# A change to a kernel

A Trainium2 kernel in raw Bass. Each change is traced through the code before it is run; then its result is given, and at the end why.

## The inputs

From the reference program:

~~~python
kernel_name = 'mk_flamingo_gated_d1_seqx_r4_57fc34'
~~~

The reference program's inputs, by name, type and shape:

~~~text
x: float32 [4, 512, 256]
ctx_2048: float32 [4, 512, 512]
mask_BxS2_ik0: int32 [4, 512]
g_xattn: float32 [1]
g_ffn: float32 [1]
L0_xattn_b: float32 [1]
L0_ffn_w_gate: int32 [768, 256]
L0_ffn_w_up: int32 [768, 256]
L0_ffn_w_down: int32 [256, 768]
~~~

## The kernel

This version passes the check below. Parts that the changes do not touch are left out, as marked.

~~~python
from contextlib import ExitStack
import concourse.bass as bass
from concourse import mybir
F32 = mybir.dt.float32
F16 = mybir.dt.float16
BF16 = mybir.dt.bfloat16
I32 = mybir.dt.int32
ALU = mybir.AluOpType
ACT = mybir.ActivationFunctionType
AX = mybir.AxisListType
P = 128
NH, DH = 8, 32
HG = P // DH
NG = NH // HG
NPART = 3
LN_EPS = 1e-5
MASK_STEP = -1e30
W_SCALE = 1.0 / 127.0
W_LIMIT = 2047.0
H_SHRINK = 1.0 / 8.0
SQUARES = 512
WARM_UP = 8
K_LIMIT = 60000.0
WIDE = "wide_"
class Plan:
    def __init__(self, common, branch, early_banks, banks, emptied_by):
        self.emptied_by = emptied_by
        self.nth, self.of_kind, self.fill, self.who, self.rank = {}, {}, {}, [], []
        self.banks, self.before, last = [], [], {}
        for place, step in enumerate(common + branch):
            kind = step[0].removeprefix(WIDE)
            assert step not in self.nth, step
            self.nth[step] = len(self.of_kind.setdefault(kind, []))
            self.of_kind[kind].append(step)
            engine = emptied_by_engine(kind, step)
            if engine is not None:
                n = self.fill[step] = len(self.who)
                choice = early_banks if place < len(common) else banks
                bank = choice[n % len(choice)]
                self.banks.append(bank)
                self.before.append(last.get(bank))
                last[bank] = n
                self.who.append(engine)
                self.rank.append(self.who.count(engine))
    def bank(self, step):
        return self.banks[self.fill[step]]
    def filled(self, step):
        return self.fill[step] + 1
    def emptied(self, step):
        n = self.fill[step]
        return self.emptied_by[self.who[n]], self.rank[n]
    def last_user(self, step):
        n = self.before[self.fill[step]]
        return None if n is None else (self.emptied_by[self.who[n]], self.rank[n])
    def early_users(self, bank):
        mine = [n for n, b in enumerate(self.banks) if b == bank]
        return [(self.emptied_by[who], max(self.rank[n] for n in mine if self.who[n] == who))
                for who in self.emptied_by if any(self.who[n] == who for n in mine)]
def emptied_by_engine(kind, step):
    if kind in ("mask_t", "k_stack", "flag_sum", "row_max", "attn_t", "k_block"):
        return "dve"
    if kind in ("mask_rows", "max_t", "q_wide", "n_t"):
        return "act"
    if kind == "q_stack":
        return "dve" if step[1] == 1 and step[2] % 2 else "act"
    if kind == "w_t":
        return "dve"
    if kind == "w_wide":
        return "act" if step[1] % 2 else "dve"
    return None
def narrow_steps(B, MT, NC):
    c, R = NC - 1, 2 * B
    queries = lambda h: [("q_stack", h // 2, 2 * (h % 2) + i) for i in range(2)]
    maxima = lambda h: [("row_max", h // 2, c, 2 * (h % 2) + i, g) for i in range(2) for g in range(NG)]
    sq = lambda i: ("squares", i)
    steps = [("stats", 1, 0), ("mask_t",), ("warm_up",), ("norm1", 0), ("high", 1, 0), ("low", 1, 0), ("k_parts", 0),
             ("mask_parts",), ("mask_rows",), ("dup", 0), ("stats", 1, 1), ("q_stack", 0, 0), ("k_stack", 0),
             ("norm1", 1), ("q_stack", 0, 1), ("high", 1, 1), ("low", 1, 1), *maxima(0)[:2], ("dup", 1),
             *maxima(0)[2:], sq(0), *queries(1), ("max_split", 0), ("max_t", 0), ("k_parts", 1), ("stats", 1, 2)]
    chores = [[sq(1)], [("w_cast", 0)], [sq(2), sq(3)], [("k_stack", 1)], [("w_t", 0)],
              [("w_cast", 1), ("w_t", 1), sq(4)],
              [sq(5), sq(6)], [("w_t", 2)], [sq(7), sq(8), ("w_t", 3)], [sq(9)], [("check",)],
              [("flag_sum",)],
              [("w_cast", 2)], [("w_t", 4)], [("w_t", 5)], [("k_parts", 2)], [("k_stack", 2)]]
    units = [(h, m) for h in range(R) for m in range(MT)]
    PER = MT
    LAG = 3
    steps, here = [], steps
    def put(ok, *what):
        steps.extend(what if ok else ())
    def unit(n):
        put(0 <= n < len(units), ("hidden", *units[n % len(units)]))
        put(0 <= n - 1 < len(units), ("h_split", *units[(n - 1) % len(units)]))
        put(0 <= n - LAG < len(units), ("down", *units[(n - LAG) % len(units)]))
        put(0 <= n - LAG < len(units) and (n - LAG) % MT == MT - 1, ("finish", (n - LAG) // MT))
    def product(n):
        put(0 <= n < len(units), ("product", *units[n % len(units)]))
    steps += here
    for r in range(R):
        n = (r - 3) * PER + PER // 2
        ahead, queued, done, normed = r + 1 < R, r + 2 < R, r >= 1, r >= 2
        mx = maxima(r + 1) if ahead else [None] * 4
        q = queries(r + 2) if queued else [None] * 2
        b, half = divmod(r, 2)
        pb, ph = divmod(r - 1, 2)
        def scores(i):
            put(True, ("scores", b, half, i // 2, c, i % 2))
        def chore():
            put(bool(chores), *(chores.pop(0) if chores else ()))
        scores(0)
        put(normed, ("norm2", r - 2))
        unit(n)
        chore()
        put(ahead, mx[0])
        product(n)
        put(done, ("weigh_o", pb, ph, 1, c), ("weigh_d", pb, ph, 0, c), ("weigh_d", pb, ph, 1, c),
            ("o_copy", pb, ph, 1))
        put(queued, ("norm1", r + 2), ("high", 1, r + 2))
        put(ahead, mx[1])
        unit(n + 1)
        chore()
        put(normed, ("high", 2, r - 2), ("low", 2, r - 2))
        scores(1)
        put(ahead, mx[2])
        product(n + 1)
        put(queued, ("low", 1, r + 2))
        unit(n + 2)
        chore()
        put(ahead, mx[3])
        put(normed, ("n_t", r - 2))
        put(done, ("attn_t", pb, 2 * ph))
        put(ahead, ("max_split", r + 1))
        scores(2)
# ... lines 134 to 147 left out
        chore()
        put(done, ("stats", 2, r - 1))
        unit(n + 5)
        put(queued, q[1])
        product(n + 5)
        put(r % 2 == 1 and r > 1 and b + 2 < B, ("k_parts", b + 2))
        put(r % 2 == 0 and r > 2 and b + 1 < B, ("k_stack", b + 1))
        put(r + 3 < R, ("stats", 1, r + 3))
        if r == 1:
            split = len(steps)
# ... lines 158 to 166 left out
    product(n + 2)
    put(True, ("stats", 2, h), ("n_t", h - 1))
    unit(n + 3)
    put(True, ("norm2", h))
# ... lines 171 to 181 left out
def wide_steps(B, MT, NC):
# ... lines 183 to 185 left out
    for b in range(B):
        steps += [("load", b)] + [(part, *w, 2 * b + h) for h in range(2) for part, w in (("stats", (1,)), ("norm1", ()))]
        steps += [("q_wide", b, g) for g in range(NG)] + [("mask_rows", b)]
        steps += [("k_block", b, c, g) for c in range(NC) for g in range(NG)]
# ... lines 190 to 199 left out
    for r in range(R):
        steps += [("stats", 2, r), ("norm2", r), ("n_t", r)]
        steps += [(kind, r, m) for m in range(MT) for kind in ("hidden", "product")]
        steps += [("down", r, m) for m in range(MT)] + [("finish", r)]
    return drain, [(WIDE + s[0], *s[1:]) for s in steps]
def flamingo_block_kernel(nc, x, ctx, mask, g_xattn, g_ffn, attn_b, w_gate, w_up, w_down, out):
    B, S, D = x.shape
    SK = ctx.shape[1]
    HID = w_gate.shape[0]
    QT, NC, MT, KD = S // P, SK // P, HID // P, D // P
    LAST = NC - 1
    NT, R, SH = B * QT, 2 * B, S // 2
    assert (NH * DH, ctx.shape[2], D, QT, NC) == (D, 2 * D, 256, 4, 4)
    Q_SCALE_SQ = 1.0 / DH
    stack = ExitStack()
    with stack:
        def sb(name, shape, dt):
            return stack.enter_context(nc.sbuf_tensor(name, shape, dt))
        def sem(name):
            return stack.enter_context(nc.semaphore(name))
        x_sb = sb("x_sb", [P, NT, D], F32)
        kv = sb("kv", [P, B, 2 * D], F32)
        kv_rest = sb("kv_rest", [P, LAST, 2 * D], F32)
        NLB = 4
# ... lines 224 to 229 left out
        NPB = 8
# ... lines 231 to 237 left out
        NHB = 4
# ... lines 239 to 254 left out
        y_scale = sb("y_scale", [P, 1], F32)
        stats = sb("stats", [P, 2, 6], F32)
        mv = sb("mv", [P, NLB, 2, 2], F32)
        var_eps = sb("var_eps", [P, NLB, 2], F32)
# ... lines 259 to 267 left out
        NSUMS = 3 * MT * D // SQUARES + 1
        square_sums = sb("square_sums", [P, NSUMS], F32)
        dump = sb("dump", [P, B, D], F32)
        NZERO = B * NC + NSUMS
        checks = sb("checks", [P, NZERO + B], F32)
        verdict = sb("verdict", [1, 4], F32)
        wide_flag = sb("wide_flag", [1, 1], I32)
# ... lines 275 to 291 left out
        ps = stack.enter_context(nc.psum_tensor("ps", [P, 8, 512], F32))
        WORK, SCORES, O_BANK, HID_BANKS, Y_BANK = (0, 1), (2, 3), 4, (5, 6), 7
        def bank32(n):
            return ps[:, n, :]
        def bank16(n):
            return ps[:, n, :].bitcast(F16)
        def bankb(n):
            return ps[:, n, :].bitcast(BF16)
        def sums_at(wide):
            return bank32(HID_BANKS[0])[:, 0:SH] if wide else bank32(O_BANK)[:, SH:2 * SH]
# ... lines 302 to 307 left out
        CONSTS = 12 + NPART
# ... lines 309 to 311 left out
        dve_done = sem("dve_done")
# ... lines 313 to 316 left out
        k_high, k_low = sem("k_high"), sem("k_low")
        var_ready, rstd_ready = sem("var_ready"), sem("rstd_ready")
        normed1, normed2 = sem("normed1"), sem("normed2")
        norm_high, norm_low, q_doubled = sem("norm_high"), sem("norm_low"), sem("q_doubled")
        w_cast, w_wide_cast = sem("w_cast"), sem("w_wide_cast")
        work_filled = sem("work_filled")
        emptied_by = {"dve": sem("work_emptied_dve"), "act": sem("work_emptied_act")}
        max_split = sem("max_split")
        scores_filled, exp_done = sem("scores_filled"), sem("exp_done")
        o_summed, weighed, o_copied = sem("o_summed"), sem("weighed"), sem("o_copied")
        x1_ready = sem("x1_ready")
        hid_filled, tanh_done, h_made = sem("hid_filled"), sem("tanh_done"), sem("h_made")
        h_high, h_low, down_done = sem("h_high"), sem("h_low"), sem("down_done")
        y_read = sem("y_read")
        stored = sem("stored")
        common, narrow = narrow_steps(B, MT, NC)
        drain, wide = wide_steps(B, MT, NC)
        plans = {is_wide: Plan(common, rest, WORK + HID_BANKS, WORK, emptied_by)
                 for is_wide, rest in ((False, narrow), (True, drain + wide))}
        branch = {False: narrow, True: drain + wide}
        def ln_slot(plan, kind, which, r):
            pre = WIDE if kind.startswith(WIDE) else ""
            return plan.nth[pre + "stats", which, r] % NLB
        def norm_before(plan, kind, which, r):
            pre = WIDE if kind.startswith(WIDE) else ""
            place = plan.nth[pre + "stats", which, r]
            return None if place < NLB else plan.of_kind["stats"][place - NLB]
        def wait_normed(eng, plan, stats_step):
            kind, which, r = stats_step
            step = (kind.replace("stats", f"norm{which}"), r)
            if step in plan.nth:
                eng.wait_ge(normed1 if which == 1 else normed2, plan.nth[step] + 1)
        def wait_norm_used(eng, plan, kind, which, r):
            before = norm_before(plan, kind, which, r)
            if before is None:
                return
            k, w, p = before
            if not k.startswith(WIDE):
                if ("low", w, p) in plan.nth:
                    eng.wait_ge(norm_low, plan.nth["low", w, p] + 1)
            elif w == 1:
                if (WIDE + "q_wide", p // 2, NG - 1) in plan.nth:
                    eng.wait_ge(work_filled, plan.filled((WIDE + "q_wide", p // 2, NG - 1)))
            else:
                eng.wait_ge(work_filled, plan.filled((WIDE + "n_t", p)))
        def norm_parts(plan, step):
            kind, which, r = step
            slot = ln_slot(plan, kind, which, r)
            if which == 2:
                n = r % 2
                return norm32[:, slot, :, :], norm16[:, n, 0, :, :], norm16[:, n, 1, :, :]
            full = norm32[:, slot, :, :].rearrange("p t (h d) -> p (t h) d", h=NH)
            return full, q_parts[:, r % NLB, :, 0, 0, :], q_parts[:, r % NLB, :, 0, 1, :]
        def key_parts(b):
            full = kv[:, b, 0:D].rearrange("p (h d) -> p h d", h=NH).unsqueeze(2).to_broadcast((P, NH, 2, DH))
            return full, k_parts[:, b % 2, :, 0, :, :], k_parts[:, b % 2, :, 1, :, :]
        def mask_blocks(step, table):
            blocks = table.rearrange("p (b c) k -> p b c k", c=NC)
            return blocks[:, :, LAST, :] if len(step) == 1 else blocks[:, step[1], :, :]
        def chunk_kv(b, c):
            return kv[:, b, :] if c == LAST else kv_rest[:, c, :]
        def q_stack_out(plan, step):
            _, b, qt = step
            return (q_stacks[:, b, :, qt * P:(qt + 1) * P],
                    bank16(plan.bank(step)).rearrange("p (h k) -> p h k", h=NH))
        def weights_out(plan, step):
            w, half = divmod(step[1], 2)
            got = bank16(plan.bank(step))[:, 0:MT * P].rearrange("p (m k) -> p m k", m=MT)
            if w < 2:
                return w_gu_t[:, w, half, :].rearrange("p (m k) -> p m k", m=MT), got
            return w_d_t[:, :, half * P:(half + 1) * P], got
        def wide_weights_out(plan, step):
            wh, part = divmod(step[1], 2)
            w, half = divmod(wh, 2)
            M2 = MT // 2
            got = bank32(plan.bank(step))[:, 0:M2 * P].rearrange("p (m k) -> p m k", m=M2)
            if w < 2:
                return (w_gu_t32[:, w, half, part * M2 * P:(part + 1) * M2 * P]
                        .rearrange("p (m k) -> p m k", m=M2), got)
            return w_d_t32[:, part * M2:(part + 1) * M2, half * P:(half + 1) * P], got
        block = stack.enter_context(nc.Block())
        def load_x(eng, r):
            eng.dma_start(x_sb[:, 2 * r:2 * r + 2, :],
                          x[r // 2, (r % 2) * SH:(r % 2 + 1) * SH, :].rearrange("(t p) d -> p t d", p=P)
                          ).then_inc(x_loaded[r], 16)
        def load_kv(eng, b):
            eng.dma_start(kv[:, b, :], ctx[b, LAST * P:SK, :]).then_inc(kv_loaded[b], 16)
        @block.sync
        def _(sp):
            load_x(sp, 0)
            for n, g in enumerate((g_xattn, g_ffn, attn_b)):
                sp.dma_start(gates[:, n:n + 1], g.partition_broadcast(P)).then_inc(gates_loaded, 16)
            load_x(sp, 1)
            load_kv(sp, 1)
            load_x(sp, 2)
            for i, w in ((0, w_gate), (1, w_up)):
                sp.dma_start(w_raw[:, i, :].rearrange("p (m d) -> p m d", d=D),
                             w.rearrange("(m p) d -> p m d", p=P)).then_inc(w_loaded[i], 16)
            load_x(sp, 3)
            sp.dma_start(w_raw[:, 2, :].rearrange("p (t h) -> p t h", h=HID),
                         w_down.rearrange("(t p) h -> p t h", p=P)).then_inc(w_loaded[2], 16)
            for b in range(2, B):
                load_kv(sp, b)
            for r in range(4, R):
                load_x(sp, r)
            def stores(is_wide):
                plan = plans[is_wide]
                for step in branch[is_wide]:
                    kind = step[0].removeprefix(WIDE)
                    if kind == "load":
                        b = step[1]
                        if b == 0:
                            sp.wait_ge(x1_ready, sum(s[0] == "attn_t" for s in common))
                            load_x(sp, 0)
                        if b >= 1:
                            used = plan.nth[WIDE + "weigh_d", b - 1, 1, NG - 1, NC - 1]
                            sp.wait_ge(weighed, used + 1)
                        sp.dma_start(kv_rest[:, :, :], ctx[b, 0:LAST * P, :].rearrange("(c p) d -> p c d", p=P)
                                     ).then_inc(kv_rest_loaded, 16)
                    elif kind == "finish":
                        r = step[1]
                        sp.wait_ge(y_read, r + 1)
                        sp.dma_start(out[r // 2, (r % 2) * SH:(r % 2 + 1) * SH, :].rearrange("(t p) d -> p t d", p=P),
                                     x_sb[:, 2 * r:2 * r + 2, :]).then_inc(stored, 16)
            sp.wait_ge(flag_ready, 1)
            flag = sp.value_load(wide_flag[0:1, 0:1], min_val=0, max_val=2)
            with sp.If(flag > 0):
                stores(True)
            with sp.Else():
                stores(False)
            sp.wait_ge(stored, 16 * R)
        @block.gpsimd
        def _(pool):
            for m in (ident32[:, :], ident16[:, :], identb[:, :], sum_cols[:, :, :]):
                pool.memset(m, 0.0).then_inc(pool_done, 1)
            pool.memset(neg_half[:, :], -0.5).then_inc(pool_done, 1)
            pool.memset(ones32[:, :], 1.0).then_inc(pool_done, 1)
            pool.memset(ones_b[:, :], 1.0).then_inc(pool_done, 1)
            pool.memset(head_rows[:, :], 0.0).then_inc(pool_done, 1)
            pool.wait_ge(pool_done, 8)
            for m in (ident32, ident16, identb):
                pool.affine_select(out=m[:, :], in_=m[:, :], compare_op=ALU.not_equal, fill=1.0, base=0,
                                   pattern=[[-1, P]], channel_multiplier=1).then_inc(pool_done, 1)
            pool.affine_select(out=sum_cols[:, :, :], in_=sum_cols[:, :, :], compare_op=ALU.not_equal, fill=1.0,
                               base=0, pattern=[[-1, NG], [1, DH]], channel_multiplier=0).then_inc(pool_done, 1)
            for part in range(NPART):
                if part:
                    pool.wait_ge(pool_done, 12 + part)
                pool.affine_select(out=head_rows[:, :], in_=head_rows[:, :], compare_op=ALU.not_equal, fill=1.0,
                                   base=-NH * part, pattern=[[-1, NH]], channel_multiplier=1).then_inc(pool_done, 1)
            def run(plan, steps):
                for step in steps:
                    kind = step[0].removeprefix(WIDE)
                    if kind == "stats":
                        place = plan.nth[step]
                        pool.wait_ge(var_ready, place + 1)
                        pool.tensor_tensor(rstd[:, place % NLB, :], var_eps[:, place % NLB, :], neg_half[:, :],
                                           ALU.pow).then_inc(rstd_ready, 1)
                    elif kind == "norm2":
                        r = step[1]
                        slot = ln_slot(plan, step[0], 2, r)
                        pre = step[0].replace("norm2", "stats")
                        pool.wait_ge(rstd_ready, plan.nth[pre, 2, r] + 1)
                        wait_norm_used(pool, plan, step[0], 2, r)
                        for i in range(2):
                            ins = pool.tensor_scalar(norm32[:, slot, i, :], x_sb[:, 2 * r + i, :],
                                                     neg_mean[:, slot, i:i + 1], rstd[:, slot, i:i + 1],
                                                     ALU.add, ALU.mult)
                        ins.then_inc(normed2, 1)
                    elif kind == "low":
                        pool.wait_ge(norm_high, plan.nth["high", step[1], step[2]] + 1)
                        full, high, low = norm_parts(plan, step)
                        pool.tensor_tensor(low, full, high, ALU.subtract).then_inc(norm_low, 1)
                    elif kind == "k_parts":
                        b = step[1]
                        pool.wait_ge(k_high, b + 1)
                        full, high, low = key_parts(b)
                        pool.tensor_tensor(low, full, high, ALU.subtract).then_inc(k_low, 1)
                    elif kind == "attn_t":
                        n = plan.nth[step]
                        t = step[1] * QT + step[2]
                        pool.wait_ge(*plan.emptied(step))
                        pool.tensor_tensor(x_sb[:, t, :], x_sb[:, t, :], attn[:, n % 2, :],
                                           ALU.add).then_inc(x1_ready, 1)
                    elif kind == "h_split":
                        _, r, m = step
                        n = r * MT + m
                        pool.wait_ge(h_high, n + 1)
                        pool.tensor_tensor(h16[:, r % 2, m, 1, :], h32[:, n % NHB, :], h16[:, r % 2, m, 0, :],
                                           ALU.subtract).then_inc(h_low, 1)
            run(plans[False], common)
            pool.wait_ge(flag_ready, 1)
            flag = pool.value_load(wide_flag[0:1, 0:1], min_val=0, max_val=2)
            with pool.If(flag > 0):
                run(plans[True], branch[True])
            with pool.Else():
                run(plans[False], narrow)
        @block.scalar
        def _(act):
            act.dma_start(mask_raw[:, :], mask.rearrange("b (c k) -> (b c) k", k=P)).then_inc(mask_loaded, 16)
            load_kv(act, 0)
            act.wait_ge(pool_done, CONSTS)
            act.activation(max_sel[:, :, :], head_rows[:, :].unsqueeze(2).to_broadcast((P, NH, P)), ACT.Copy
                           ).then_inc(selector_ready, 1)
            def run(plan, steps):
                for step in steps:
                    kind, is_wide = step[0].removeprefix(WIDE), step[0].startswith(WIDE)
                    if kind == "high":
                        _, which, r = step
                        wait_normed(act, plan, ("stats", which, r))
                        old = r - (NLB if which == 1 else 2)
                        if old >= 0:
                            act.wait_ge(work_filled, plan.filled(
                                ("q_stack", old // 2, 2 * (old % 2) + 1) if which == 1 else ("n_t", old)))
                        full, high, _ = norm_parts(plan, step)
                        act.activation(high, full, ACT.Copy).then_inc(norm_high, 1)
                        if step == ("high", 1, 1):
                            act.wait_ge(gates_loaded, 48)
                            act.activation(tanh_g[:, :], gates[:, 0:2], ACT.Tanh).then_inc(tanh_ready, 1)
                    elif kind == "mask_rows":
                        act.wait_ge(zeros_written, 1)
                        act.wait_ge(work_filled, plan.filled(step))
                        act.activation(mask_blocks(step, bias_rows)[0:NPART, :, :],
                                       bankb(plan.bank(step))[0:NPART, 0:4 * P].rearrange("p (c k) -> p c k", k=P),
# ... lines 541 to 548 left out
                    elif kind == "squares":
# ... lines 550 to 552 left out
                        if i < NSUMS - 1:
                            w, part = divmod(i, MT * D // SQUARES)
                            act.wait_ge(w_loaded[w], 16)
                            act.activation(dump[:, 0:SQUARES // D, :],
                                           w_raw[:, w, part * SQUARES:(part + 1) * SQUARES].rearrange(
                                               "p (m d) -> p m d", d=D), ACT.Square,
                                           accum_out=square_sums[:, i:i + 1]).then_inc(squares_summed, 1)
                        else:
                            for b in range(B):
                                act.wait_ge(kv_loaded[b], 16)
                            act.activation(dump[:, :, :], kv[:, :, 0:D], ACT.Square, scale=W_LIMIT / K_LIMIT,
                                           accum_out=square_sums[:, i:i + 1]).then_inc(squares_summed, 1)
                    elif kind == "q_wide":
                        act.wait_ge(work_filled, plan.filled(step))
# ... lines 567 to 626 left out
                    elif kind == "h_split":
                        _, r, m = step
                        n = r * MT + m
                        act.wait_ge(h_made, n + 1)
                        if r >= 2:
                            act.wait_ge(down_done, (r - 2) * MT + m + 1)
                        act.activation(h16[:, r % 2, m, 0, :], h32[:, n % NHB, :], ACT.Copy).then_inc(h_high, 1)
            run(plans[False], common)
            act.wait_ge(flag_ready, 1)
            flag = act.value_load(wide_flag[0:1, 0:1], min_val=0, max_val=2)
            with act.If(flag > 0):
                run(plans[True], branch[True])
            with act.Else():
                run(plans[False], narrow)
        @block.vector
        def _(dve):
            count = [0]
            def mine(ins):
                ins.then_inc(dve_done, 1)
                count[0] += 1
            def wait_mine():
                dve.wait_ge(dve_done, count[0])
            def mask_steps(step, plan):
                dve.wait_ge(mask_loaded, 16)
                dve.tensor_copy(mask_f[:, :], mask_raw[:, :]).then_inc(mask_cast, 1)
                dve.wait_ge(work_filled, plan.filled(step))
                dve.tensor_copy(mask_k[:, :], bank32(plan.bank(step))[:, 0:B * NC]).then_inc(emptied_by["dve"], 1)
                dve.wait_ge(*plan.emptied(step))
                mine(dve.tensor_scalar(key_bias[:, :], mask_k[:, :], -1.0, 1.0, ALU.mult, ALU.add))
                mine(dve.tensor_scalar(checks[:, 0:B * NC], mask_k[:, :], 0.0, None, ALU.not_equal))
                last = mask_k[:, :].rearrange("p (b c) -> p b c", c=NC)[:, :, LAST]
                mine(dve.tensor_scalar(checks[:, NZERO:NZERO + B], last, 1.0, None, ALU.is_ge))
                wait_mine()
                mine(dve.memset(checks[:, 0:B * NC].rearrange("p (b c) -> p b c", c=NC)[:, :, LAST], 0.0))
            def mask_parts_steps():
                wait_mine()
                dve.wait_ge(gates_loaded, 48)
                mine(dve.tensor_scalar(key_bias[:, :], key_bias[:, :], MASK_STEP, gates[:, 2:3], ALU.mult, ALU.add))
                wait_mine()
                dve.tensor_scalar(key_bias[:, :], key_bias[:, :], 3e38, -3e38, ALU.min, ALU.max
                                  ).then_inc(key_bias_ready, 1)
                dve.wait_ge(key_bias_ready, 1)
                mine(dve.tensor_copy(bias_parts[:, :, 0], key_bias[:, :]))
                wait_mine()
                mine(dve.tensor_tensor(rest[:, :], key_bias[:, :], bias_parts[:, :, 0], ALU.subtract))
                wait_mine()
                mine(dve.tensor_copy(bias_parts[:, :, 1], rest[:, :]))
                wait_mine()
                dve.tensor_tensor(bias_parts[:, :, 2], rest[:, :], bias_parts[:, :, 1], ALU.subtract
                                  ).then_inc(bias_split, 1)
            def run(plan, steps):
                for step in steps:
                    kind, is_wide = step[0].removeprefix(WIDE), step[0].startswith(WIDE)
                    if kind == "stats":
                        _, which, r = step
                        place = plan.nth[step]
                        slot = place % NLB
                        if which == 1:
                            dve.wait_ge(x_loaded[r], 32 if is_wide and r == 0 else 16)
                        else:
                            attn_t = (step[0].replace("stats", "attn_t"), r // 2, 2 * (r % 2) + 1)
                            dve.wait_ge(x1_ready, plan.nth[attn_t] + 1)
                        before = norm_before(plan, *step)
                        if before is not None:
                            wait_normed(dve, plan, before)
                        for i in range(2):
                            mine(dve.bn_stats(stats[:, i, :], x_sb[:, 2 * r + i, :]))
                        wait_mine()
                        for i in range(2):
                            mine(dve.bn_aggr(mv[:, slot, i, :], stats[:, i, :]))
                        wait_mine()
                        if which == 2:
                            dve.tensor_scalar(neg_mean[:, slot, :], mv[:, slot, :, 0], -1.0, None, ALU.mult)
                        dve.tensor_scalar(var_eps[:, slot, :], mv[:, slot, :, 1], LN_EPS,
                                          1.0 / Q_SCALE_SQ if which == 1 else 1.0, ALU.add, ALU.mult
                                          ).then_inc(var_ready, 1)
                    elif kind == "norm1":
                        r = step[1]
                        slot = ln_slot(plan, step[0], 1, r)
                        dve.wait_ge(rstd_ready, plan.nth[step[0].replace("norm1", "stats"), 1, r] + 1)
                        wait_norm_used(dve, plan, step[0], 1, r)
                        for i in range(2):
                            ins = dve.tensor_scalar(norm32[:, slot, i, :], x_sb[:, 2 * r + i, :],
                                                    mv[:, slot, i, 0:1], rstd[:, slot, i:i + 1],
                                                    ALU.subtract, ALU.mult)
                        ins.then_inc(normed1, 1)
                    elif kind == "dup":
                        r = step[1]
                        dve.wait_ge(norm_low, plan.nth["low", 1, r] + 1)
                        src, dst = (q_parts[:, r % NLB, :, a, :, :].rearrange("p h l d -> p h (l d)")
                                    for a in range(2))
                        dve.tensor_copy(dst, src).then_inc(q_doubled, 1)
                    elif kind == "mask_t":
                        mask_steps(step, plan)
                    elif kind == "mask_parts":
                        mask_parts_steps()
                    elif kind == "k_parts":
                        b = step[1]
                        dve.wait_ge(kv_loaded[b], 16)
                        full, high, _ = key_parts(b)
                        if b >= 2:
                            dve.wait_ge(work_filled, plan.filled(("k_stack", b - 2)))
                        dve.tensor_scalar(high, full, K_LIMIT, -K_LIMIT, ALU.min, ALU.max).then_inc(k_high, 1)
                    elif kind == "w_cast":
                        i = step[1]
                        dve.wait_ge(w_loaded[i], 16)
                        dve.tensor_scalar(w16[:, i, :], w_raw[:, i, :], W_LIMIT, -W_LIMIT, ALU.min, ALU.max
                                          ).then_inc(w_cast, 1)
                    elif kind == "check":
                        dve.wait_ge(squares_summed, NSUMS)
                        dve.tensor_scalar(checks[:, B * NC:NZERO], square_sums[:, :], W_LIMIT * W_LIMIT, None,
                                          ALU.is_gt).then_inc(checks_made, 1)
                    elif kind == "flag_sum":
                        dve.wait_ge(work_filled, plan.filled(step))
                        counts = bank32(plan.bank(step))
                        mine(dve.tensor_reduce(verdict[:, 0:1], counts[0:1, 0:NZERO], AX.X, ALU.add))
                        dve.tensor_reduce(verdict[:, 1:2], counts[0:1, NZERO:NZERO + B], AX.X, ALU.min
                                          ).then_inc(emptied_by["dve"], 1)
                        wait_mine()
                        dve.wait_ge(*plan.emptied(step))
                        mine(dve.scalar_tensor_tensor(out=verdict[:, 2:3], in0=verdict[:, 1:2], scalar=1.0,
                                                      in1=verdict[:, 0:1], op0=ALU.is_lt, op1=ALU.add))
                        wait_mine()
                        dve.tensor_scalar(wide_flag[:, :], verdict[:, 2:3], 1.0, None, ALU.min
                                          ).then_inc(flag_ready, 1)
                    elif kind == "q_stack" and emptied_by_engine(kind, step) == "dve":
                        dve.wait_ge(work_filled, plan.filled(step))
                        dve.tensor_copy(*q_stack_out(plan, step)).then_inc(emptied_by["dve"], 1)
                    elif kind == "k_stack":
                        dve.wait_ge(work_filled, plan.filled(step))
                        dve.tensor_copy(k_stacks[:, step[1], :, :],
                                        bank16(plan.bank(step)).rearrange("p (h k) -> p h k", h=NH)
                                        ).then_inc(emptied_by["dve"], 1)
                    elif kind in ("w_t", "w_wide"):
                        i = step[1]
                        if kind == "w_wide" and i % 4 == 0:
                            if i:
                                dve.wait_ge(work_filled, plan.filled((step[0], i - 1)))
                            dve.tensor_copy(w32, w_raw[:, i // 4, :]).then_inc(w_wide_cast, 1)
                        if emptied_by_engine(kind, step) == "dve":
                            dve.wait_ge(work_filled, plan.filled(step))
                            dst, src = weights_out(plan, step) if kind == "w_t" else wide_weights_out(plan, step)
                            dve.tensor_copy(dst, src).then_inc(emptied_by["dve"], 1)
                    elif kind == "k_block":
                        _, b, c, g = step
                        dve.wait_ge(work_filled, plan.filled(step))
                        for j in range(HG):
                            rows = slice(j * DH, (j + 1) * DH)
                            ins = dve.tensor_copy(k_blocks[rows, c, g * HG + j, :],
                                                  bank32(plan.bank(step))[rows, 0:P])
                        ins.then_inc(emptied_by["dve"], 1)
                    elif kind == "row_max":
                        _, b, c, qt, g = step
                        dve.wait_ge(work_filled, plan.filled(step))
                        n = plan.nth[step[0].replace("row_max", "max_split"), 2 * b + qt // 2]
                        if n >= 2 and qt % 2 == 0 and g == 0:
                            dve.wait_ge(max_split, n - 1)
                        if is_wide:
                            dst = max_c[:, qt, g * HG:(g + 1) * HG, c]
                        else:
                            dst = neg_max[:, qt, g * HG:(g + 1) * HG]
                        dve.tensor_reduce(dst, bank32(plan.bank(step)).rearrange("p (h k) -> p h k", h=HG),
                                          AX.X, ALU.max, negate=not is_wide).then_inc(emptied_by["dve"], 1)
                    elif kind == "max_split":
                        h, n = step[1], plan.nth[step]
                        b, qts = h // 2, slice(2 * (h % 2), 2 * (h % 2) + 2)
                        row_max = step[0].replace("max_split", "row_max")
                        dve.wait_ge(*plan.emptied((row_max, b, LAST, 2 * (h % 2) + 1, NG - 1)))
                        if n >= 2:
                            before = plan.of_kind["max_t"][n - 2]
                            dve.wait_ge(work_filled, plan.filled(before))
                        if n == 0:
                            dve.wait_ge(zeros_written, 1)
                        if is_wide:
                            mine(dve.tensor_reduce(neg_max[:, qts, :], max_c[:, qts, :, :], AX.X, ALU.max,
                                                   negate=True))
                            wait_mine()
                        mine(dve.tensor_copy(max_parts[:, qts, 0, :], neg_max[:, qts, :]))
                        wait_mine()
                        mine(dve.tensor_tensor(max_rest[:, qts, :], neg_max[:, qts, :], max_parts[:, qts, 0, :],
                                               ALU.subtract))
                        wait_mine()
                        mine(dve.tensor_copy(max_parts[:, qts, 1, :], max_rest[:, qts, :]))
                        wait_mine()
                        dve.tensor_tensor(max_parts[:, qts, 2, :], max_rest[:, qts, :], max_parts[:, qts, 1, :],
                                          ALU.subtract).then_inc(max_split, 1)
                    elif kind == "attn_t":
                        n = plan.nth[step]
                        got = bank32(plan.bank(step))
                        dve.wait_ge(work_filled, plan.filled(step))
                        if n == 0:
                            dve.wait_ge(tanh_ready, 1)
                        if n >= 2:
                            dve.wait_ge(x1_ready, n - 1)
                        sums = got[:, NG * P:(NG + 1) * P].rearrange("p (j d) -> p d j", d=DH)[:, 0:NG, :]
                        mine(dve.reciprocal(recip[:, n % 2, :].rearrange("p (g j) -> p g j", g=NG), sums))
                        wait_mine()
                        dve.scalar_tensor_tensor(
                            out=attn[:, n % 2, :].rearrange("p (h d) -> p h d", d=DH),
                            in0=got[:, 0:NG * P].rearrange("p (h d) -> p h d", d=DH), scalar=tanh_g[:, 0:1],
                            in1=recip[:, n % 2, :].unsqueeze(2).to_broadcast((P, NH, DH)),
                            op0=ALU.mult, op1=ALU.mult).then_inc(emptied_by["dve"], 1)
                    elif kind == "product":
                        _, r, m = step
                        n = r * MT + m
                        got = bank32(HID_BANKS[n % 2])
                        dve.wait_ge(tanh_done, n + 1)
                        mine(dve.scalar_tensor_tensor(out=gated[:, n % 2, :], in0=tanh_h[:, n % 2, :], scalar=1.0,
                                                      in1=got[:, 0:SH], op0=ALU.add, op1=ALU.mult))
                        wait_mine()
                        if is_wide:
                            dst = h_wide[:, r % 2, m, :]
                            if r >= 2:
                                dve.wait_ge(down_done, (r - 2) * MT + m + 1)
                        else:
                            dst = h32[:, n % NHB, :]
                            if n >= NHB:
                                dve.wait_ge(h_low, n - NHB + 1)
                        dve.scalar_tensor_tensor(out=dst, in0=got[:, SH:2 * SH],
                                                 scalar=0.5 * W_SCALE * W_SCALE * H_SHRINK, in1=gated[:, n % 2, :],
                                                 op0=ALU.mult, op1=ALU.mult).then_inc(h_made, 1)
# ... lines 848 to 859 left out
            dve.wait_ge(tanh_ready, 1)
            mine(dve.tensor_scalar(y_scale[:, :], tanh_g[:, 1:2], W_SCALE / H_SHRINK, None, ALU.mult))
            wait_mine()
            dve.wait_ge(flag_ready, 1)
# ... lines 864 to 878 left out
        def _(pe):
            pe.wait_ge(pool_done, CONSTS)
            def open_work(plan, step):
                last = plan.last_user(step)
                if last is not None:
                    pe.wait_ge(*last)
                return plan.bank(step)
            def run(plan, steps):
                for step in steps:
# ... lines 888 to 898 left out
                    elif kind == "flag_sum":
                        n = open_work(plan, step)
                        pe.wait_ge(checks_made, 1)
                        pe.matmul(bank32(n)[0:1, 0:NZERO + B], ones32[:, 0:1], checks[:, :], start=True, stop=True
                                  ).then_inc(work_filled, 1)
                    elif kind == "mask_rows":
# ... lines 905 to 1128 left out
_INS = ['x', 'ctx_2048', 'mask_BxS2_ik0', 'g_xattn', 'g_ffn', 'L0_xattn_b', 'L0_ffn_w_gate', 'L0_ffn_w_up',
        'L0_ffn_w_down']
_OUTS = [((4, 512, 256), 'float32')]
def kernel(**inputs):
# ... lines 1133 to 1138 left out
    for name in _INS:
        a = _np.ascontiguousarray(inputs[name])
        arrays[f"in_{name}_dram"] = a
        args.append(nc.dram_tensor(f"in_{name}_dram", a.shape, _mybir.dt.from_np(a.dtype), kind="ExternalInput").ap())
    for i, (shape, dtype) in enumerate(_OUTS):
        dt = _mybir.dt.from_np(_np.dtype(dtype))
        args.append(nc.dram_tensor(f"out_{i}_dram", shape, dt, kind="ExternalOutput").ap())
# ... lines 1146 to 1150 left out
~~~

## The check

Each version is built for the chip and then run in the instruction-level simulator with its race detector on. The run must end, and the outputs must be finite and agree with the reference within bounds. A version can fail by a data race, a semaphore race, a deadlock, NaN or inf, wrong values, a read of memory that it has not written, or a refusal by the build. The simulator fills memory that was never written with NaN and refuses most reads of bytes that still belong to an earlier tile.

## Change 1, to the kernel above

~~~diff
--- before.py
+++ after.py
@@ -427,6 +427,7 @@
                         b = step[1]
                         if b == 0:
                             sp.wait_ge(x1_ready, sum(s[0] == "attn_t" for s in common))
+                            sp.wait_ge(var_ready, plan.nth["stats", 2, 0] + 1)
                             load_x(sp, 0)
                         if b >= 1:
                             used = plan.nth[WIDE + "weigh_d", b - 1, 1, NG - 1, NC - 1]
@@ -734,7 +735,7 @@
                                           ).then_inc(w_cast, 1)
                     elif kind == "check":
                         dve.wait_ge(squares_summed, NSUMS)
-                        dve.tensor_scalar(checks[:, B * NC:NZERO], square_sums[:, :], W_LIMIT * W_LIMIT, None,
+                        dve.tensor_scalar(checks[:, B * NC:NZERO], square_sums[:, :], -1.0, None,
                                           ALU.is_gt).then_inc(checks_made, 1)
                     elif kind == "flag_sum":
                         dve.wait_ge(work_filled, plan.filled(step))
~~~

### Trace

1. The diff, hunk by hunk.
   - Hunk 1, SyncE queue: one wait on `var_ready` at `plan.nth["stats", 2, 0] + 1`, before the wide branch's `load_x(sp, 0)`. It touches `x_sb[:, 0:2, :]` and `x_loaded[0]`.
   - Hunk 2, VectorE `check`: the immediate of the `is_gt` becomes -1.0. It touches `checks[:, B*NC:NZERO]`, then `wide_flag`. Shapes and increments are unchanged.

2. Hunk 2, value. `square_sums` holds ScalarE `Square` accumulations, so every entry is at least 0 and `> -1.0` gives 1.0. The first version compared with 2047² and would give 0 for ordinary weights. The chores list sq(1) to sq(9) beside sq(0), so ten sums, which fits `NSUMS = 3*MT*256/512 + 1` with MT = 6. `flag_sum` adds `counts[0:1, 0:NZERO]`, giving at least 10. The third `verdict` op adds 0 or 1, and `min` with 1.0 writes `wide_flag = 1`. That is inside `max_val=2`. The printed SyncE, GpSimd and ScalarE queues all take `If(flag > 0)`. The wide branch now runs always, so its ordering matters.

3. Does hunk 1's key exist in the wide plan? With r = 1, `put(done, ("stats", 2, r - 1))` emits ("stats", 2, 0) before `split = len(steps)`. The printed stats order is (1,0), (1,1), (1,2), then (1,3) at r = 0, then (2,0) and (1,4) at r = 1: places 0 to 5. The lookup gives 4 and the wait is for 5. The split itself is left out, but the name `common` and `split` fit this. No KeyError is seen.

4. Can the wait block for ever? VectorE adds 1 to `var_ready` per `stats` in its common run, and that run needs nothing from SyncE after the flag. The SyncE loads it uses were issued before `sp.wait_ge(flag_ready, 1)`. Value 5 arrives; no cycle.

5. What does the wait protect? Stats (2,0) reads `x_sb[:, 0:2, :]` through `bn_stats`, after `x1_ready` 2. Without the new line SyncE could reload `x_sb` on the same `x1_ready` value while those reads run. With it, the fifth increment sits on `var_eps`, after `wait_mine()` for both `bn_stats` and both `bn_aggr`. The reads have completed. Other users of these tiles include norm1 for r = 0, observed complete through `normed1`, and GpSimd's `attn_t`, covered by `x1_ready`. `norm2` for r = 0 is emitted only at r = 2, after the split.

6. Is `x_loaded[0]` ambiguous? The early wait is 16 and was met before the reload is issued. The wide stats waits for 32, the full count of both DMAs; the Trainium skill on DMA says only the full increment means the data landed. Closed.

7. Do the slots survive the change of branch? Wide (1,0) has place 6, slot 2, before it (1,2): norm1 for 2 is in the common steps at r = 0, so `wait_normed` holds. Place 7 meets (1,3), normed at r = 1. Place 8, slot 0, follows (2,0), which has no norm2 in this plan, so no wait is made. Does GpSimd's `pow` on `var_eps` slot 0 still run? Wide norm1 of place 6 waited `rstd_ready` 7, which covers the fifth `pow`. Place 9, after (1,4), is covered the same way.

8. `norm32` slot 0 at place 8: `wait_norm_used` finds no ("low", 2, 0). Its last writer was norm1 of (1,0), whose low was awaited by `dup` 0 on VectorE. Slot 1 closes by `dup` 1.

9. Wide `product` writes `h_wide[:, r % 2, m, :]` and from r = 2 waits `down_done`. Common holds no unit: n runs -15 to -10, then -9 to -4, so counts start at 0. `kv_rest` reloads wait for the last `weigh_d`. `max_c` reuse waits `max_split` n - 1. Nothing fails here.

10. The drain, the aliasing of `w32`, the ScalarE and TensorE wide steps are left out, so their ordering cannot be settled here.

11. Weighing: the change sends the run through the wide branch, which computes the same block in another way, and adds an order for its reload. The riskiest access is the DMA into `x_sb[:, 0:2, :]`, closed by `sp.wait_ge(var_ready, plan.nth["stats", 2, 0] + 1)`. The forecast is a pass; the chief remaining risk is a race in the unprinted wide steps.

Verdict before the run: it passes the check (chance of passing: 73 in 100).

### Result

The version passed the check.

## Why change 1 passed

A near version failed with a data race:

~~~text
RaceCondition: Single-core race (core 0)
WRITE(x_sb) without proper synchronization with prior op READ(x_sb) which is DVE instruction #91, but this WRITE is only synchronized with DVE instructions through #90. The current op is SDMA packets on HWDGE queue of SP (qSPDynamicHW) engines 0,1,2,3,4,5,6,7,8,9,10,11,12,13,14,15 (#17 on engine 0).
Prior Instruction I-2069 : DVE BNStats wait:S[normed1]>=1 out=[dt.float32@stats_set:[[12, 128], [1, 6]]] in=[dt.float32@x_sb_set:[[4096, 128], [1, 256]]]  update:S[dve_done]++1
[cut]
~~~

From that version to this one:

~~~diff
--- before.py
+++ after.py
@@ -21,5 +21,5 @@
 SQUARES = 512
 WARM_UP = 8
-K_LIMIT = 60001.0
+K_LIMIT = 60000.0
 WIDE = "wide_"
 class Plan:
@@ -428,4 +428,5 @@
                         if b == 0:
                             sp.wait_ge(x1_ready, sum(s[0] == "attn_t" for s in common))
+                            sp.wait_ge(var_ready, plan.nth["stats", 2, 0] + 1)
                             load_x(sp, 0)
                         if b >= 1:
~~~

The place most likely to break is the reload `load_x(sp, 0)` in the wide branch. The changed check makes every printed `square_sums` test give 1.0, so `wide_flag` is 1 and the branch runs.

The reload overwrites `x_sb[:, 0:2, :]`, which VectorE reads with `bn_stats` for `("stats", 2, 0)`. Both sides waited on `x1_ready`, so that semaphore alone lets the DMA start beside those reads. The added `sp.wait_ge(var_ready, plan.nth["stats", 2, 0] + 1)` waits for 5. The fifth increment sits on the `var_eps` write, after `wait_mine()` has covered both `bn_stats`.

The near version lacked this line. It also had `K_LIMIT` at 60001.0, which in the printed code is only the bound of the `k_parts` clamp and part of a `Square` scale, so it orders nothing. Its message names the pair: a WRITE of `x_sb` by the SP DMA queue against DVE instruction #91, a BNStats, synchronized only through #90. That BNStats carries `wait:S[normed1]>=1`, which is what `wait_normed` gives for place 4, the `("stats", 2, 0)` step; likely it is the first of the two reads. The rule, from the message: a write must be ordered after the completion of the earlier read, and reaching a common cause does not order them. The first kernel prints no such wait either; with its W_LIMIT² threshold the flag likely stays 0 for ordinary inputs, in which case the reload did not run (not run).

On a chip. No chip run of this version is shown, and a pass in the simulator leaves that open.

The trace in hindsight. The forecast was right. Step 5 decided it: it named the reload against the `bn_stats` reads and the wait that closes it, which is the pair the message shows. Recounted: places 0 to 5 for common stats, wait value 5, n from -15 to -10 and -9 to -4, MT = 6 with ten sums. Steps 3, 5 and 7 lean on left-out lines: the split, the second `attn_t` of the first half, and the drain, assumed to add no `stats` or `norm2`. The pass settles the doubt of step 10 in the simulator, for the unprinted wide steps on this input.

To carry over. When a change makes a rarely taken branch run, check that each DMA it issues over a live buffer waits for the completion of the last reader, and not only for the event that released that reader.
